# A change to a kernel

A Trainium2 kernel in Tile for eight cores. Each change is traced through the code before it is run; then its result is given, and at the end why.

## The inputs

From the reference program:

~~~python
kernel_name = 'mk_rec_standalone_d1_rec_r8_23d28b'
_drawn_inputs = setup_float32
def setup_float32(seed: int=0):
    np.random.seed(seed)
    _w = jnp.asarray
    def _rec_inputs():
        import jax
        import jax.numpy as jnp
        _rk = jax.random.key(0)
        r_inputs = -0.000611745 + 1.00059 * jax.random.normal(jax.random.fold_in(_rk, 1), (2048, 39, 16), jnp.float32)
        return r_inputs
    r_inputs = _rec_inputs()
    def _L0_rec_setup():
        import jax, jax.numpy as jnp
        import numpy as np
        B, M, K = (512, 39, 16)
        CIN_LAYERS = [128, 128, 128]
        key = jax.random.key(0)
        ks = jax.random.split(key, 8)
        inputs = jax.random.normal(ks[0], (B, M, K), jnp.float32)
        params = {}
        h = M
        for i, f in enumerate(CIN_LAYERS):
            params[f'W{i}'] = jax.random.normal(ks[1 + 2 * i], (h * M, f), jnp.float32) * 0.05
            params[f'b{i}'] = jnp.zeros((f,), jnp.float32)
            h = f // 2
        out_size = sum((f // 2 for f in CIN_LAYERS))
        params['W_lin'] = jax.random.normal(ks[7], (out_size, 1), jnp.float32) * 0.05
        return {'inputs': inputs, **params}
    _L0_rec_all = _L0_rec_setup()
    _L0_rec_in = {k: v for k, v in _L0_rec_all.items() if k in ('W0', 'b0', 'W1', 'b1', 'W2', 'b2', 'W_lin')}
    del _L0_rec_all
    return {'r_inputs': r_inputs, 'L0_rec_W0': _L0_rec_in['W0'], 'L0_rec_b0': _L0_rec_in['b0'], 'L0_rec_W1': _L0_rec_in['W1'], 'L0_rec_b1': _L0_rec_in['b1'], 'L0_rec_W2': _L0_rec_in['W2'], 'L0_rec_b2': _L0_rec_in['b2'], 'L0_rec_W_lin': _L0_rec_in['W_lin']}
def setup_float32(seed=0):
    import zlib
    import numpy as np
    out = dict(_drawn_inputs(seed))
    spreads = {'L0_rec_b0': (0.0, 0.1), 'L0_rec_b1': (0.0, 0.1), 'L0_rec_b2': (0.0, 0.458)}
    factors = {}
    for name, (base, spread) in spreads.items():
        noise = np.random.default_rng([zlib.crc32(name.encode()), seed]).standard_normal(out[name].shape)
        drawn = base * np.exp(spread * noise) if base else spread * noise
        out[name] = jnp.asarray(drawn.astype(out[name].dtype))
    for name, factor in factors.items():
        out[name] = (out[name] * factor).astype(out[name].dtype)
    return out
def setup_inputs():
    return {k: jnp.asarray(v).astype(jnp.bfloat16) for k, v in setup_float32(0).items()}
~~~

## The kernel

This version passes the check below.

~~~python
import ml_dtypes
import numpy as np
import concourse.bass as bass
from concourse import mybir
BF = mybir.dt.bfloat16
F32 = mybir.dt.float32
AF = mybir.ActivationFunctionType
ALU = mybir.AluOpType
ET = mybir.EngineType
NC = 8
N = 512
T = 20
G = 10
R6 = 12
def input_shard_spec():
    return {"r_inputs": (("core_a", "core_b", "hbm"), None, None)}
def _blocks():
    rows = [(0, a, divmod(40 * a, 39)) for a in range(39)]
    for d in range(1, 21):
        rows += [(d, a, divmod(40 * a + d, 39)) for a in range(38 if d < 20 else 19)]
    assert len({tuple(sorted(p)) for _, _, p in rows}) == 780 == len(rows)
    return rows
def _constants():
    rows = _blocks()
    sums = np.zeros((128, 7, 128), np.float32)
    fold = np.zeros((128, 7, 39), np.float32)
    incid = sorted({(r // 128, d) for r, (d, _, _) in enumerate(rows)})
    sym = np.zeros((76, len(incid), 128), np.float32)
    for r, (d, a, (h, m)) in enumerate(rows):
        t, p = divmod(r, 128)
        for q in {h, m}:
            sums[q, t, p] = sums[64 + q, t, p] = 1.0
            if h != m:
                fold[p, t, q] -= 1.0
        if h == m:
            fold[p, t, h] += 1.0
        for col in (p, 64 + p) if t == 6 else (p,):
            i = incid.index((t, d))
            if d == 0:
                sym[a if a < 38 else 75, i, col] += 2.0
            elif d == 20:
                sym[a, i, col] += 1.0
                sym[a + 19, i, col] += 1.0
            else:
                sym[a, i, col] += 1.0
                sym[38 + (a + d - 1) % 38, i, col] += 1.0
    bf = lambda v: np.ascontiguousarray(v.reshape(v.shape[0], -1)).astype(ml_dtypes.bfloat16)
    return incid, bf(np.eye(128, dtype=np.float32)), bf(sums), bf(fold), bf(sym)
def kernel(tc, ins, outs):
    nc = tc.nc
    x, out = ins["r_inputs"], outs[0]
    W0, W1, W2 = (ins[f"L0_rec_W{i}"] for i in range(3))
    b0, b1, b2 = (ins[f"L0_rec_b{i}"] for i in range(3))
    wlin = ins["L0_rec_W_lin"]
    incid, ident_np, sums_np, fold_np, sym_np = _constants()
    ident_d = nc.inline_tensor(ident_np, name="c_ident")
    sums_d = nc.inline_tensor(sums_np, name="c_sums")
    fold_d = nc.inline_tensor(fold_np, name="c_fold")
    sym_d = nc.inline_tensor(sym_np, name="c_sym")
    NI = len(incid)
    xd = nc.dram_tensor("xd", [40, NC * N], BF)
    with (
        tc.tile_pool(name="const", bufs=1) as cp,
        tc.tile_pool(name="bx", bufs=3) as bp,
        tc.tile_pool(name="prod", bufs=5) as pp,
        tc.tile_pool(name="sq", bufs=2) as sp,
        tc.tile_pool(name="act", bufs=3) as ap,
        tc.tile_pool(name="pz", bufs=3, space=bass.MemoryType.PSUM) as pz,
        tc.tile_pool(name="ps", bufs=2, space=bass.MemoryType.PSUM) as ps,
        tc.tile_pool(name="py", bufs=1, space=bass.MemoryType.PSUM) as py,
        tc.manual_schedule(engines={ET.PE, ET.Activation, ET.DVE, ET.SP, ET.Pool}),
    ):
        zero = cp.tile([128, N], BF, name="zero")
        xn = cp.tile([128, 2, 1024], BF, name="xn")
        ident = cp.tile([128, 128], BF, name="ident")
        sums = cp.tile([128, 7, 128], BF, name="sums")
        fold = cp.tile([128, 7, 39], BF, name="fold")
        sym = cp.tile([76, NI, 128], BF, name="sym")
        wn = cp.tile([76, 21, 128], BF, name="wn")
        w1 = cp.tile([128, T, 128], BF, name="w1")
        w2 = cp.tile([128, T, 64], BF, name="w2")
        bias_b = cp.tile([128, 3], BF, name="bias_b")
        bias = cp.tile([128, 3], F32, name="bias")
        wl = cp.tile([128, 2, 32], BF, name="wl")
        xT = cp.tile([128, NC, N], BF, name="xT")
        junk = cp.tile([128, 1], F32, name="junk")
        ones = cp.tile([128, 1], BF, name="ones")
        sel = cp.tile([128, 10, 128], BF, name="sel")
        def w0_rows(first, step):
            return bass.AP(tensor=W0[:, :].tensor, offset=W0[:, :].offset + first * 128,
                           ap=[[40 * 128, 38], [step * 128, 21], [1, 128]])
        xv = lambda bt: x[bt * 128:(bt + 1) * 128].rearrange("b m k -> b (m k)")
        flat = lambda v: v.rearrange("p t f -> p (t f)")
        half_i = NI // 2
        nc.sync.dma_start(out=xn[:, 0, 0:624], in_=xv(0))
        nc.scalar.dma_start(out=ident[:], in_=ident_d[:, :])
        nc.sync.dma_start(out=xn[:, 1, 0:624], in_=xv(1))
        nc.sync.dma_start(out=flat(sums[0:39]), in_=sums_d[0:39])
        nc.sync.dma_start(out=flat(sums[64:103]), in_=sums_d[0:39])
        nc.sync.dma_start(out=wn[0:38], in_=w0_rows(0, 1))
        nc.sync.dma_start(out=wn[38:76], in_=w0_rows(40, -1))
        nc.sync.dma_start(out=flat(sym[:, 0:half_i]), in_=sym_d[:, 0:half_i * 128])
        nc.sync.dma_start(out=flat(sym[:, half_i:NI]), in_=sym_d[:, half_i * 128:NI * 128])
        nc.sync.dma_start(out=flat(fold[:]), in_=fold_d[:, :])
        nc.vector.memset(zero[:], 0.0)
        nc.vector.memset(xn[:, :, 624:1024], 0.0)
        nc.vector.memset(wl[:], 0.0)
        nc.vector.memset(ones[:], 1.0)
        nc.vector.memset(w1[64:128, T - 1], 0.0)
        nc.vector.memset(w2[64:128, T - 1], 0.0)
        nc.scalar.activation(junk[:], zero[:, 0:1], AF.Square)
        col = lambda v, a, n: v[a:a + n].unsqueeze(1)
        nc.gpsimd.dma_start(out=bias_b[:, 0:1], in_=col(b0, 0, 128))
        nc.gpsimd.dma_start(out=bias_b[:, 1:2], in_=col(b1, 0, 128))
        nc.gpsimd.dma_start(out=wl[:, 0, 0:1], in_=wlin[0:128])
        for half in range(2):
            r = slice(64 * half, 64 * half + 64)
            nc.gpsimd.dma_start(out=bias_b[r, 2:3], in_=col(b2, 0, 64))
            nc.gpsimd.dma_start(out=wl[r, 1, 0:1], in_=wlin[128:192])
        warm = py.tile([128, N], F32, name="warm", tag="z2")
        def warm_up(n):
            for i in range(n):
                nc.tensor.matmul(warm[:], zero[:, 0:128], zero[:], start=True, stop=True)
        warm_up(7)
        bx = {}
        def bx_tile(c):
            if c not in bx:
                bx[c] = bp.tile([128, T, N], BF, name="b")
            return bx[c]
        def load_b(c, gs):
            b = bx_tile(c)
            for g in gs:
                for half in range(2):
                    lo = half * T + g * 5
                    src = xd[lo:lo + 5, c * N:(c + 1) * N].unsqueeze(0).to_broadcast([64, 5, N])
                    nc.sync.dma_start(out=b[half * 64:(half + 1) * 64, g * 5:(g + 1) * 5], in_=src)
        def make_b(c, t):
            b = bx_tile(c)
            s = ps.tile([128, 2, N], F32, name="s", tag="s")
            for i in range(2):
                nc.tensor.matmul(s[:, i], sel[:, t + i - 10], xT[:, c], start=True, stop=True)
            nc.scalar.activation(b[:, t:t + 2], s[:], AF.Copy)
        def transpose(c, pool, tag, eng):
            pt = pool.tile([128, N], BF, name="pt", tag=tag)
            for i in range(4):
                k, bt = divmod(c * 4 + i, 2)
                src = xn[:, bt].rearrange("p (m k) -> p k m", k=16)[:, k]
                for half in range(2):
                    nc.tensor.matmul(pt[half * 64:half * 64 + 64, i * 128:(i + 1) * 128], src, ident[:],
                                     is_transpose=True, start=True, stop=True, tile_position=(0, 64 * half))
            if eng is nc.vector:
                nc.vector.tensor_copy(out=xT[:, c], in_=pt[:])
            else:
                nc.scalar.activation(xT[:, c], pt[:], AF.Copy)
        def store_xd(c, n):
            nc.sync.dma_start(out=xd[:, c * N:(c + n) * N], in_=xT[0:40, c:c + n].rearrange("p c n -> p (c n)"))
        sq = {}
        def sums_burst(parts):
            for i0 in range(0, len(parts), 2):
                s = ps.tile([128, 2, N], F32, name="s", tag="s")
                for i, (c, t) in enumerate(parts[i0:i0 + 2]):
                    nc.tensor.matmul(s[:, i], sums[64 * i:64 * i + 39, t], xT[64 * i:64 * i + 39, c],
                                     start=True, stop=True, tile_position=(64 * i, 0))
                c, t = parts[i0]
                if c not in sq:
                    sq[c] = sp.tile([128, 6, N], BF, name="sq")
                nc.scalar.activation(sq[c][:, t:t + 2], s[:], AF.Square)
        def sums_last(j):
            s = ps.tile([128, 2, N], F32, name="s", tag="s")
            for i in range(2):
                nc.tensor.matmul(s[64 * i:64 * i + 64, 0], sums[64 * i:64 * i + 39, 6, 0:64],
                                 xT[64 * i:64 * i + 39, 2 * j + i], start=True, stop=True,
                                 tile_position=(64 * i, 64 * i))
            sq["last", j] = sp.tile([128, N], BF, name="sq6")
            nc.scalar.activation(sq["last", j][:], s[:, 0], AF.Square)
        def l0_sums(j):
            a, b = 2 * j, 2 * j + 1
            return [lambda: sums_burst([(a, 0), (a, 1), (a, 2), (a, 3)]),
                    lambda: sums_burst([(a, 4), (a, 5), (b, 0), (b, 1)]),
                    lambda: sums_burst([(b, 2), (b, 3), (b, 4), (b, 5)]),
                    lambda: sums_last(j)]
        wh = cp.tile([128, 7, 128], BF, name="wh")
        w0t = cp.tile([128, 128], BF, name="w0t")
        st = {}
        def evict(z, layer, r01, fast=False):
            a = ap.tile([128, N], BF, name=f"a{layer}")
            bcol = bias[:, layer:layer + 1]
            nc.scalar.activation(a[64:128], z[64:128], AF.Relu, bias=bcol[64:128])
            if fast:
                nc.vector.tensor_copy(out=a[0:64], in_=a[64:128])
            else:
                nc.scalar.activation(a[0:64], z[64:128], AF.Relu, bias=bcol[64:128])
            nc.scalar.activation(r01[64 * layer:64 * layer + 64], z[0:64], AF.Relu, bias=bcol[0:64])
            return a
        def l0_six(c):
            z = pz.tile([128, N], F32, name="z", tag="z")
            for n, t in enumerate((1, 2, 3, 4, 5, 0)):
                nc.tensor.matmul(z[:], w0t[:] if t == 0 else wh[:, t], sq[c][:, t], start=n == 0, stop=False)
            return z
        def l0_last(c, z):
            i = c % 2
            nc.tensor.matmul(z[:], wh[64 * i:64 * i + R6, 6], sq["last", c // 2][64 * i:64 * i + R6],
                             start=False, stop=True, tile_position=(64 * i, 0))
        def l0_out(c, z, fast=False):
            r01 = ap.tile([128, N], BF, name="r01", bufs=NC)
            st[c] = (evict(z, 0, r01, fast), r01)
        W1v = W1[:, :].rearrange("(h m) f -> h m f", m=39)
        W2v = W2[:, :].rearrange("(h m) f -> h m f", m=39)
        transpose(0, ps, "s", nc.vector)
        store_xd(0, 1)
        transpose(1, pz, "z", nc.vector)
        store_xd(1, 1)
        nc.sync.dma_start(out=w1[0:64], in_=W1v[:, 0:20])
        nc.sync.dma_start(out=w1[64:128, 0:19], in_=W1v[:, 20:39])
        load_b(0, range(4))
        load_b(1, [0, 1])
        sums_burst([(0, 0), (0, 1)])
        transpose(2, pz, "z", nc.vector)
        warm_up(1)
        sums_burst([(0, 2), (0, 3)])
        transpose(3, pz, "z", nc.vector)
        warm_up(2)
        store_xd(2, 2)
        nc.vector.tensor_copy(out=bias[:], in_=bias_b[:])
        for half in range(2):
            cols = ident[:, 20 * half + 10:20 * half + 20].unsqueeze(2).to_broadcast([128, 10, 64])
            nc.vector.tensor_copy(out=sel[:, :, 64 * half:64 * half + 64], in_=cols)
        sums_burst([(0, 4), (0, 5)])
        sums_last(0)
        warm_up(2)
        pw = [pz.tile([128, 4, 128], F32, name="pw", tag="z") for _ in range(2)]
        for i, (t, d) in enumerate(incid):
            nc.tensor.matmul(pw[t // 4][:, t % 4], sym[:, i], wn[:, d], start=i == 0 or incid[i - 1][0] != t,
                             stop=i == NI - 1 or incid[i + 1][0] != t)
        nc.scalar.activation(wh[:, 0:4], pw[0][:], AF.Copy, scale=0.5)
        nc.vector.tensor_scalar(out=wh[:, 4:7], in0=pw[1][:, 0:3], scalar1=0.5, scalar2=None, op0=ALU.mult)
        nc.vector.tensor_copy(out=w0t[:], in_=wh[:, 0])
        sums_burst([(1, 0), (1, 1)])
        transpose(4, pz, "z", nc.vector)
        pf = py.tile([39, 128], F32, name="pf", tag="z2")
        for t in range(7):
            k = 128 if t < 6 else R6
            nc.tensor.matmul(pf[:], fold[0:k, t], wh[0:k, t], start=t == 0, stop=t == 6)
        nc.vector.tensor_copy(out=w0t[0:39], in_=pf[:])
        z = l0_six(0)
        l0_last(0, z)
        l0_out(0, z, fast=True)
        sums_burst([(1, 2), (1, 3)])
        sums_burst([(1, 4), (1, 5)])
        for c in range(5, NC):
            transpose(c, pz, "z", nc.vector)
        store_xd(4, 4)
        def products(a, b, lo, n):
            p = pp.tile([128, G, N], BF, name="p")
            nc.vector.tensor_tensor(out=p[:, 0:n], in0=b[:, lo:lo + n],
                                    in1=a[:].unsqueeze(1).to_broadcast([128, n, N]), op=ALU.mult)
            return [(p, i) for i in range(n)]
        def mm1(z, c, p, lo, n, first, last):
            for i in range(n):
                q, k = p[lo + i]
                nc.tensor.matmul(z[:], w1[:, lo + i], q[:, k], start=first and i == 0, stop=last and i == n - 1)
        def layer1(c, between):
            a, r01 = st[c]
            p = products(a, bx[c], 0, 10) + products(a, bx[c], 10, 10)
            z = pz.tile([128, N], F32, name="z", tag="z")
            for lo in (0, 10):
                if lo in between:
                    between[lo]()
                mm1(z, c, p, lo, 10, lo == 0, lo == 10)
            return evict(z, 1, r01)
        def layer1_start(nxt):
            p0 = sum((products(st[0][0], bx[0], lo, 5) for lo in (0, 5, 10, 15)), [])
            zc = pz.tile([128, N], F32, name="z", tag="z")
            mm1(zc, 0, p0, 0, 5, True, False)
            z = l0_six(1)
            l0_last(1, z)
            l0_out(1, z)
            mm1(zc, 0, p0, 5, 5, False, False)
            make_b(1, 10)
            make_b(1, 12)
            mm1(zc, 0, p0, 10, 5, False, False)
            make_b(1, 14)
            mm1(zc, 0, p0, 15, 5, False, True)
            a0 = evict(zc, 1, st[0][1])
            make_b(1, 16)
            make_b(1, 18)
            p1 = {lo: products(st[1][0], bx[1], lo, 5) for lo in (0, 10, 5, 15)}
            p1 = p1[0] + p1[5] + p1[10] + p1[15]
            zc = pz.tile([128, N], F32, name="z", tag="z")
            nxt[0]()
            mm1(zc, 1, p1, 0, 5, True, False)
            mm1(zc, 1, p1, 10, 5, False, False)
            nxt[1]()
            mm1(zc, 1, p1, 5, 5, False, False)
            mm1(zc, 1, p1, 15, 5, False, True)
            a1 = evict(zc, 1, st[1][1])
            nxt[2]()
            nxt[3]()
            return a0, a1
        def layer2(pa, pb):
            z2 = py.tile([128, N], F32, name="z2", tag="z2")
            for t in range(T):
                for i, p in enumerate((pa, pb)):
                    q, n = p[t]
                    nc.tensor.matmul(z2[64 * i:64 * i + 64], w2[:, t], q[:, n],
                                     start=t == 0, stop=t == T - 1, tile_position=(0, 64 * i))
            r2 = ap.tile([128, N], BF, name="r2", bufs=NC // 2)
            nc.scalar.activation(r2[:], z2[:], AF.Relu, bias=bias[:, 2:3])
            return r2
        pooled = []
        for j in range(NC // 2):
            c0, c1 = 2 * j, 2 * j + 1
            last = j + 1 == NC // 2
            nxt = [] if last else l0_sums(j + 1)
            if j == 0:
                nc.sync.dma_start(out=w2[0:64], in_=W2v[:, 0:20, 0:64])
                nc.sync.dma_start(out=w2[64:128, 0:19], in_=W2v[:, 20:39, 0:64])
                load_b(2, range(4))
                a0, a1 = layer1_start(nxt)
            else:
                a0 = layer1(c0, {0: nxt[0], 10: nxt[1]} if nxt else {})
                if not last:
                    load_b(c0 + 2, range(4))
                a1 = layer1(c1, {0: nxt[2], 10: nxt[3]} if nxt else {})
            pooled += [(st[c0][1], 0), (st[c1][1], 0)]
            pa = products(a0, bx[c0], 0, 10) + products(a0, bx[c0], 10, 10)
            if not last:
                zs = [l0_six(c) for c in (c0 + 2, c1 + 2)]
                for i, z in enumerate(zs):
                    l0_last(c0 + 2 + i, z)
                for i, z in enumerate(zs):
                    l0_out(c0 + 2 + i, z)
                load_b(c1 + 2, range(4))
                pb = products(a1, bx[c1], 0, 10) + products(a1, bx[c1], 10, 10)
                pooled.append((layer2(pa, pb), 1))
        y4 = ps.tile([128, 256], F32, name="y4", tag="s")
        pieces = [(r, w, k) for r, w in pooled for k in range(2)]
        for i, (r, w, k) in enumerate(pieces):
            g = i % 4
            nc.tensor.matmul(y4[32 * g:32 * g + 32], wl[:, w], r[:, k * 256:(k + 1) * 256],
                             start=i < 4, stop=i >= len(pieces) - 4, tile_position=(0, 32 * g))
        ysum = cp.tile([128, 256], BF, name="ysum")
        ylow = cp.tile([128, 256], BF, name="ylow")
        nc.scalar.activation(ysum[:], y4[:], AF.Copy)
        pb = []
        for lo in (0, 5, 10, 15):
            pb += products(a1, bx[c1], lo, 5)
        nc.vector.tensor_tensor(out=ylow[:], in0=y4[:], in1=ysum[:], op=ALU.subtract)
        r2 = layer2(pa, pb)
        yps = ps.tile([1, 256], F32, name="yps", tag="s")
        nc.tensor.matmul(yps[:], ones[:], ysum[:], start=True, stop=False)
        nc.tensor.matmul(yps[:], ones[:], ylow[:], start=False, stop=False)
        for k in range(2):
            nc.tensor.matmul(yps[:], wl[:, 1, 0:1], r2[:, k * 256:(k + 1) * 256], start=False, stop=k == 1)
        y = cp.tile([1, 256], BF, name="y")
        nc.scalar.activation(y[:], yps[:], AF.Copy)
        every = cp.tile([1, 8, 256], BF, name="every")
        with tc.collective(replica_groups=[list(range(8))], shared_outs=[every[:]], sems=1) as cc:
            (recv,) = cc.sems
            cc.remote_dma_broadcast_einops(every[:], y[:], remote_sem=recv, repeat="R p f -> S p R f")
            cc.wait_inc(recv, 16, acquire=[every[:]])
        nc.sync.dma_start(out=out[:, :].rearrange("(o r f) u -> o r (f u)", o=1, r=8), in_=every[:])
~~~

## The check

Each version is built for the chip and then run in the instruction-level simulator with its race detector on. The run must end, and the outputs must be finite and agree with the reference within bounds. A version can fail by a data race, a semaphore race, a deadlock, NaN or inf, wrong values, a read of memory that it has not written, or a refusal by the build. The simulator fills memory that was never written with NaN and refuses most reads of bytes that still belong to an earlier tile. Tile gives a tile its slot at its first write; tiles of one tag take their slots in the order in which the code first writes them, while other ready work may be reordered; a deadlock over slots is found when the kernel is built.

## Change 1, to the kernel above

~~~diff
--- before.py
+++ after.py
@@ -181,6 +181,9 @@
                     lambda: sums_last(j)]
         wh = cp.tile([128, 7, 128], BF, name="wh")
         w0t = cp.tile([128, 128], BF, name="w0t")
+        for half in range(2):
+            cols = ident[:, 20 * half + 10:20 * half + 20].unsqueeze(2).to_broadcast([128, 10, 64])
+            nc.vector.tensor_copy(out=sel[:, :, 64 * half:64 * half + 64], in_=cols)
         st = {}
         def evict(z, layer, r01, fast=False):
             a = ap.tile([128, N], BF, name=f"a{layer}")
@@ -206,7 +209,7 @@
             st[c] = (evict(z, 0, r01, fast), r01)
         W1v = W1[:, :].rearrange("(h m) f -> h m f", m=39)
         W2v = W2[:, :].rearrange("(h m) f -> h m f", m=39)
-        transpose(0, ps, "s", nc.vector)
+        transpose(0, pz, "z", nc.vector)
         store_xd(0, 1)
         transpose(1, pz, "z", nc.vector)
         store_xd(1, 1)
@@ -214,42 +217,43 @@
         nc.sync.dma_start(out=w1[64:128, 0:19], in_=W1v[:, 20:39])
         load_b(0, range(4))
         load_b(1, [0, 1])
-        sums_burst([(0, 0), (0, 1)])
+        store_xd(2, 2)
+        nc.sync.dma_start(out=w2[0:64], in_=W2v[:, 0:20, 0:64])
+        nc.sync.dma_start(out=w2[64:128, 0:19], in_=W2v[:, 20:39, 0:64])
+        load_b(2, range(4))
+        sums_burst([(0, 0), (0, 1), (0, 2), (0, 3)])
         transpose(2, pz, "z", nc.vector)
-        warm_up(1)
-        sums_burst([(0, 2), (0, 3)])
+        warm_up(2)
+        sums_burst([(0, 4), (0, 5)])
+        nc.vector.tensor_copy(out=bias[:], in_=bias_b[:])
+        pw = [pz.tile([128, 4, 128], F32, name="pw", tag="z") for _ in range(2)]
+        def symmetrize(g):
+            for i, (t, d) in enumerate(incid):
+                if t // 4 == g:
+                    nc.tensor.matmul(pw[g][:, t % 4], sym[:, i], wn[:, d], start=i == 0 or incid[i - 1][0] != t,
+                                     stop=i == NI - 1 or incid[i + 1][0] != t)
+            n = 4 - g
+            nc.vector.tensor_scalar(out=wh[:, 4 * g:4 * g + n], in0=pw[g][:, 0:n], scalar1=0.5, scalar2=None,
+                                    op0=ALU.mult)
+        symmetrize(0)
+        nc.vector.tensor_copy(out=w0t[:], in_=wh[:, 0])
+        sums_last(0)
+        symmetrize(1)
         transpose(3, pz, "z", nc.vector)
-        warm_up(2)
-        store_xd(2, 2)
-        nc.vector.tensor_copy(out=bias[:], in_=bias_b[:])
-        for half in range(2):
-            cols = ident[:, 20 * half + 10:20 * half + 20].unsqueeze(2).to_broadcast([128, 10, 64])
-            nc.vector.tensor_copy(out=sel[:, :, 64 * half:64 * half + 64], in_=cols)
-        sums_burst([(0, 4), (0, 5)])
-        sums_last(0)
-        warm_up(2)
-        pw = [pz.tile([128, 4, 128], F32, name="pw", tag="z") for _ in range(2)]
-        for i, (t, d) in enumerate(incid):
-            nc.tensor.matmul(pw[t // 4][:, t % 4], sym[:, i], wn[:, d], start=i == 0 or incid[i - 1][0] != t,
-                             stop=i == NI - 1 or incid[i + 1][0] != t)
-        nc.scalar.activation(wh[:, 0:4], pw[0][:], AF.Copy, scale=0.5)
-        nc.vector.tensor_scalar(out=wh[:, 4:7], in0=pw[1][:, 0:3], scalar1=0.5, scalar2=None, op0=ALU.mult)
-        nc.vector.tensor_copy(out=w0t[:], in_=wh[:, 0])
         sums_burst([(1, 0), (1, 1)])
-        transpose(4, pz, "z", nc.vector)
         pf = py.tile([39, 128], F32, name="pf", tag="z2")
         for t in range(7):
             k = 128 if t < 6 else R6
             nc.tensor.matmul(pf[:], fold[0:k, t], wh[0:k, t], start=t == 0, stop=t == 6)
         nc.vector.tensor_copy(out=w0t[0:39], in_=pf[:])
+        sums_burst([(1, 2), (1, 3)])
         z = l0_six(0)
         l0_last(0, z)
         l0_out(0, z, fast=True)
-        sums_burst([(1, 2), (1, 3)])
         sums_burst([(1, 4), (1, 5)])
-        for c in range(5, NC):
-            transpose(c, pz, "z", nc.vector)
-        store_xd(4, 4)
+        z = l0_six(1)
+        l0_last(1, z)
+        l0_out(1, z)
         def products(a, b, lo, n):
             p = pp.tile([128, G, N], BF, name="p")
             nc.vector.tensor_tensor(out=p[:, 0:n], in0=b[:, lo:lo + n],
@@ -269,34 +273,28 @@
                 mm1(z, c, p, lo, 10, lo == 0, lo == 10)
             return evict(z, 1, r01)
         def layer1_start(nxt):
-            p0 = sum((products(st[0][0], bx[0], lo, 5) for lo in (0, 5, 10, 15)), [])
             zc = pz.tile([128, N], F32, name="z", tag="z")
-            mm1(zc, 0, p0, 0, 5, True, False)
-            z = l0_six(1)
-            l0_last(1, z)
-            l0_out(1, z)
-            mm1(zc, 0, p0, 5, 5, False, False)
-            make_b(1, 10)
-            make_b(1, 12)
-            mm1(zc, 0, p0, 10, 5, False, False)
-            make_b(1, 14)
-            mm1(zc, 0, p0, 15, 5, False, True)
-            a0 = evict(zc, 1, st[0][1])
-            make_b(1, 16)
-            make_b(1, 18)
-            p1 = {lo: products(st[1][0], bx[1], lo, 5) for lo in (0, 10, 5, 15)}
-            p1 = p1[0] + p1[5] + p1[10] + p1[15]
-            zc = pz.tile([128, N], F32, name="z", tag="z")
-            nxt[0]()
-            mm1(zc, 1, p1, 0, 5, True, False)
-            mm1(zc, 1, p1, 10, 5, False, False)
-            nxt[1]()
-            mm1(zc, 1, p1, 5, 5, False, False)
-            mm1(zc, 1, p1, 15, 5, False, True)
-            a1 = evict(zc, 1, st[1][1])
-            nxt[2]()
+            zd = pz.tile([128, N], F32, name="z", tag="z")
+            (a0, r0), (a1, r1) = st[0], st[1]
+            for n, (lo, made) in enumerate(((0, [10, 12]), (5, [14]), (10, [16]), (15, [18]))):
+                p = [None] * lo + products(a0, bx[0], lo, 5)
+                mm1(zc, 0, p, lo, 5, n == 0, n == 3)
+                for t in made:
+                    make_b(1, t)
+                if n < 3:
+                    transpose(4 + n, py, "z2", nc.vector)
+            out0 = evict(zc, 1, r0)
+            for n, lo in enumerate((10, 15, 0, 5)):
+                p = [None] * lo + products(a1, bx[1], lo, 5)
+                mm1(zd, 1, p, lo, 5, n == 0, n == 3)
+                if n == 0:
+                    transpose(7, py, "z2", nc.vector)
+                    store_xd(4, 4)
+                if n < 3:
+                    nxt[n]()
+            out1 = evict(zd, 1, r1)
             nxt[3]()
-            return a0, a1
+            return out0, out1
         def layer2(pa, pb):
             z2 = py.tile([128, N], F32, name="z2", tag="z2")
             for t in range(T):
@@ -313,9 +311,6 @@
             last = j + 1 == NC // 2
             nxt = [] if last else l0_sums(j + 1)
             if j == 0:
-                nc.sync.dma_start(out=w2[0:64], in_=W2v[:, 0:20, 0:64])
-                nc.sync.dma_start(out=w2[64:128, 0:19], in_=W2v[:, 20:39, 0:64])
-                load_b(2, range(4))
                 a0, a1 = layer1_start(nxt)
             else:
                 a0 = layer1(c0, {0: nxt[0], 10: nxt[1]} if nxt else {})
~~~

### Trace

1. The diff, hunk by hunk.
- Hunk 1: the two copies that fill `sel` move up, before any transpose; they read `ident`.
- Hunk 2: `transpose(0, …)` takes its PSUM tile from `pz`, tag `z`, instead of `ps`, tag `s`.
- Hunk 3: `store_xd(2, 2)`, both `w2` loads and `load_b(2, range(4))` go right after `load_b(1, [0, 1])`. `sums_burst` takes four parts. The symmetrisation splits into `symmetrize(0)` and `symmetrize(1)`, with `transpose(3)` after both. `l0_six(1)` and its eviction move forward. `transpose(4)` and the loop over 5 to 7 leave this place, with `store_xd(4, 4)`.
- Hunk 4: `layer1_start` is rewritten with `zc` and `zd`; transposes 4 to 7 use `py`, tag `z2`.
- Hunk 5: the old `w2` and `load_b(2)` lines go.

2. Hunk 1. Is `ident` written before `sel` is copied? `nc.scalar.dma_start(out=ident[:], in_=ident_d[:, :])` stands earlier. The copies read columns 10:20 and 30:40 and fill `sel[:, :, 0:64]` and `sel[:, :, 64:128]`, the whole tile. The operands are SBUF on the Vector engine, bf16 to bf16. The first reader is `make_b` inside `layer1_start`. Nothing is missing here.

3. Hunk 2. Tag `z` has 3 slots of one bank. `transpose(0)`, `transpose(1)` and `transpose(2)` take the three; each is freed by its own `nc.vector.tensor_copy(out=xT[:, c], in_=pt[:])`. No transpose waits on a later instruction through this tag. PSUM stays at 3 + 2·2 + 1 = 8 banks.

4. Hunk 3, `store_xd(2, 2)`. The body with c = 2, n = 2 is `nc.sync.dma_start(out=xd[:, 1024:2048], in_=xT[0:40, 2:4]…)`. Who has written `xT[:, 2]` and `xT[:, 3]` by this line? The writers of `xT` are the copies inside `transpose`. In the order of the new code these are:
- `transpose(0)`, which writes `xT[:, 0]`, then `store_xd(0, 1)`;
- `transpose(1)`, which writes `xT[:, 1]`, then `store_xd(1, 1)`;
- the `w1` loads, `load_b(0)`, `load_b(1, [0, 1])`;
- `store_xd(2, 2)`, reading `xT[0:40, 2:4]`;
- `sums_burst`, and only then `transpose(2)`, which writes `xT[:, 2]`;
- after `symmetrize(1)`, `transpose(3)`, which writes `xT[:, 3]`.

No memset covers `xT`; the memsets name `zero`, `xn`, `wl`, `ones`, `w1` and `w2`. In the version before, `store_xd(2, 2)` stood after both transposes.

5. Could the dependency tracking turn this around, so that the store waits for the later transposes? Dependencies follow each instruction's access history as it is traced. At the store, the history of `xT[:, 2:4]` is empty, so there is no read-after-write edge. When `transpose(2)` is traced, its copy into `xT[:, 2]` meets an earlier read of those bytes, so the edge is write-after-read: the copy waits for the store. The order is therefore fixed the wrong way, with no race. The printed lines add no manual dependency. `xT` as a tile has its slot already, from the first write in `transpose(0)`, so the read is not one of a tile without an address.

6. What the store carries. `xT` lies in `cp` with `bufs=1` and is the only tile of its tag, so its chunks 2 and 3 hold bytes that nothing has written, and the simulator fills those with NaN. All 40 rows × 1024 columns go to `xd[:, 1024:2048]`. `load_b(2, range(4))` then reads `xd[lo:lo+5, 1024:1536]` for `lo` = 0, 5, 10, 15 and 20, 25, 30, 35, and fills `bx[2]` wholly with that content. `load_b(3)` in the main loop reads `xd[:, 1536:2048]`, also from the same store. No second store writes columns 1024:2048; `store_xd(4, 4)` writes 2048:4096.

7. Where it goes on. At j = 1, `layer1(2, …)` calls `products(a, bx[2], 0, 10)`, a multiply of a finite `a` with NaN, so `p` is NaN, and `mm1` accumulates it into `z`. Even if the read itself were not caught, non-finite values would enter the network for chunks 2 and 3.

8. Could the build stop earlier over slots? Tag `z` is first written by `pw[0]`, then `pw[1]`, then the `transpose(3)` tile. `symmetrize(0)` evicts `pw[0]` and `symmetrize(1)` evicts `pw[1]`, before `transpose(3)` in the code. `l0_six(0)` and `l0_six(1)` follow, each evicted. `zc` and `zd` then take two slots; only `zd` waits, for loop two. No cycle appears. Tag `b` has 3 slots: `bx[0]`, `bx[1]`, `bx[2]` fill exactly three, so the early `load_b(2)` waits for none.

9. SP queue: the early store does not wait for a transpose 2 or 3 that would wait for it, so the write-after-read edge closes no loop. The later `store_xd(4, 4)` stands after `transpose(7)`, the last of 4 to 7.

10. `symmetrize`. For g = 0, t runs 0 to 3, n = 4, writing `wh[:, 0:4]`; for g = 1, t = 4 to 6, n = 3, writing `wh[:, 4:7]`. `w0t` is copied from `wh[:, 0]` after `symmetrize(0)`. Groups of one bank run one after another, since `incid` is sorted by t; as the Trainium skill's PSUM page states, `first_mm` clears bits and leaves data, so finished groups keep their sums.

11. `layer1_start`. For `zc`, lo = 0, 5, 10, 15, with start at n = 0 and stop at n = 3. For `zd`, lo = 10, 15, 0, 5; the `[None] * lo` padding makes `p[lo + i]` the right product and `w1[:, lo + i]` matches. `bx[1]` entries 10 to 19 are made by `make_b` at t = 10, 12, 14, 16, 18 in the first loop, before the second reads them. Tag `z2`, one slot, passes from `warm` to `pf`, then to the transposes, each freed by its copy.

12. Weighing. Steps 8 to 11 show no build refusal or deadlock. Step 4 is certain on every schedule: `store_xd(2, 2)` reads `xT[0:40, 2:4]` before its only writers, and step 5 shows that the tracked edge holds the writers back. It is met first, before the NaN of step 7 reaches a product. The forecast is a failure by a read of never-written SBUF; a report worded as NaN is the nearest alternative, since the fill is NaN.

Verdict before the run: it reads memory that it has not written, or goes out of bounds (chance of passing: 4 in 100).

### Result

The version read memory that it had not written, or went out of bounds.

~~~text
concourse.bass_interp.WorkerFailure: Worker process crashed during simulation: 1 (exit code 1), 2 (exit code 1), 3 (exit code 1), 4 (exit code 1), 5 (exit code 1), 6 (exit code 1), 7 (exit code 1), 8 (exit code 1)
Worker 1 raised RuntimeError: Attempt to read data for sbuf tensor xT_132 (id: 18) accessed memory that's uninitialized
(The other workers' errors are in this exception's `raised`, and on stderr.)
~~~

## Trying a fix

Step 4 found this fault. The uninitialized SBUF tensor `xT_132` (id 18) that worker 1 reports is `xT`, whose chunks 2 and 3 `store_xd(2, 2)` reads before their transposes. The store must follow `transpose(3)`, and `load_b(2, range(4))` must follow the store.

~~~diff
--- before.py
+++ after.py
@@ -218,8 +218,6 @@
         load_b(0, range(4))
         load_b(1, [0, 1])
-        store_xd(2, 2)
         nc.sync.dma_start(out=w2[0:64], in_=W2v[:, 0:20, 0:64])
         nc.sync.dma_start(out=w2[64:128, 0:19], in_=W2v[:, 20:39, 0:64])
-        load_b(2, range(4))
         sums_burst([(0, 0), (0, 1), (0, 2), (0, 3)])
         transpose(2, pz, "z", nc.vector)
@@ -241,4 +239,6 @@
         symmetrize(1)
         transpose(3, pz, "z", nc.vector)
+        store_xd(2, 2)
+        load_b(2, range(4))
         sums_burst([(1, 0), (1, 1)])
         pf = py.tile([39, 128], F32, name="pf", tag="z2")
~~~

Both `xT` chunks are written before the store, and `load_b(2, range(4))` reads columns that the store has filled. The `w2` loads stay early. `bx[2]` still takes the third of three `b` slots, before `load_b(3)`. No tile or bank is added. The remaining risk is a second fault in the rewritten `layer1_start`, such as a cycle over `z` or `z2`, but every tile there is evicted before its slot is needed again. Chance of passing: 90 in 100.

The patched version passed the check.

The pass bears out the missing order between the transposes and the store; the patched version was not run on a chip. The patch cures the fault. It gives up the early store and the early `load_b(2, range(4))`, which now wait behind `symmetrize(1)` and `transpose(3)`, and keeps the early `w2` loads. Another place to mend is the transposes: both could be issued ahead of the early store, which was not tried.

## Why change 1 failed

The rule comes from the code order and Tile's dependency tracking: of the writes to its bytes, a read waits only for those traced before it, and a write traced later waits for the read. Before the change, `store_xd(2, 2)` stood after both transposes. A chip would be harmed (not run): the store would copy whatever SBUF held, and `load_b(2, ...)` and `load_b(3, ...)` would feed it to the products.

The trace in hindsight. The forecast before the run was right. Steps 4 and 5 decided it and hold.

Step 8 has a false statement: "Tag `z` is first written by `pw[0]`". The first tiles of that tag are those of `transpose(0)`, `transpose(1)` and `transpose(2)`, as step 3 has it, and `pw[0]` is the fourth. The finding does not rest on it.

The pass of the patched version settles, for the simulator, the doubts of steps 8, 10 and 11 about PSUM slots, `symmetrize` and `layer1_start`, whose code it keeps. It does not keep the early `load_b(2, range(4))` of step 8 or the early store of step 9; but the failing version reached the simulator, so its build had found no deadlock over slots. The NaN path of step 7 was never reached: the read itself stopped the run. No second fault showed.

To carry over. When a change moves a store or load earlier to start its DMA sooner, list, for every chunk it reads, the writes whose values it needs and check that each is traced before it; a write traced afterwards is made to wait for the read, so no race report will appear.
